# Earlier slot masks, a two-step hand-over of the dispatch tables, and a reordered projection loop

A Trainium2 kernel in raw Bass, reviewed for correctness before it was run.

## The reference

~~~python
import numpy as np
import jax
import jax.numpy as jnp
def _softmax(x, axis=-1):
    return jax.nn.softmax(x, axis=axis)
def _gelu(x):
    return jax.nn.gelu(x, approximate=True)
def _silu(x):
    return jax.nn.silu(x)
def _sigmoid(x):
    return jax.nn.sigmoid(x)
def _layernorm(x, axis=-1, eps=1e-05):
    m = jnp.mean(x, axis=axis, keepdims=True)
    v = jnp.var(x, axis=axis, keepdims=True)
    return (x - m) / jnp.sqrt(v + eps)
def _scatter_add(tgt, idx, src, axis=0):
    return tgt.at[idx].add(src)
def _segment_sum(src, seg, n):
    return jax.ops.segment_sum(src, seg, n)
kernel_name = 'mk_early_fusion_d1_tok_img1024_r4_6d58b0'
def setup_inputs(seed: int=0):
    np.random.seed(seed)
    _w = jnp.asarray
    def _rec_inputs():
        import jax
        import jax.numpy as jnp
        _rk = jax.random.key(seed)
        x = -0.00016672 + 0.999947 * jax.random.normal(jax.random.fold_in(_rk, 1), (64, 3, 96, 96), jnp.float32)
        txt = 0.00213415 + 1.41303 * jax.random.normal(jax.random.fold_in(_rk, 2), (64, 32, 256), jnp.float32)
        return (x, txt)
    x, txt = _rec_inputs()
    def _L0_tok_setup():
        import jax, jax.numpy as jnp
        import numpy as np
        EMBED_DIM = 256
        IMAGE_SIZE = 96
        CHANNELS = 3
        PATCH = 16
        NUM_PATCHES = (IMAGE_SIZE // PATCH) ** 2
        PATCH_DIM = PATCH * PATCH * CHANNELS
        def _patchify(x, patch):
            B, C, H, W = x.shape
            hp, wp = (H // patch, W // patch)
            x = x.reshape(B, C, hp, patch, wp, patch)
            x = x.transpose(0, 2, 4, 1, 3, 5)
            return x.reshape(B, hp * wp, C * patch * patch)
        key = jax.random.key(seed)
        k_x, k_w, k_b, k_cls, k_pos = jax.random.split(key, 5)
        x = jax.random.normal(k_x, (64, CHANNELS, IMAGE_SIZE, IMAGE_SIZE), dtype=jnp.float32)
        W = jax.random.normal(k_w, (EMBED_DIM, PATCH_DIM), dtype=jnp.float32) / np.sqrt(PATCH_DIM)
        b = jax.random.normal(k_b, (EMBED_DIM,), dtype=jnp.float32) * 0.01
        cls_token = jax.random.normal(k_cls, (1, 1, EMBED_DIM), dtype=jnp.float32)
        pos_embedding = jax.random.normal(k_pos, (1, 1 + NUM_PATCHES, EMBED_DIM), dtype=jnp.float32)
        return {'x': x, 'W': W, 'b': b, 'cls_token': cls_token, 'pos_embedding': pos_embedding}
    _L0_tok_all = _L0_tok_setup()
    _L0_tok_in = {k: v for k, v in _L0_tok_all.items() if k in ('W', 'b', 'cls_token', 'pos_embedding')}
    del _L0_tok_all
    def _L0_attn_setup():
        import jax, jax.numpy as jnp
        import numpy as np
        key = jax.random.key(seed)
        ks = jax.random.split(key, 5)
        B, T, D = (4, 1024, 256)
        x = jax.random.normal(ks[0], (B, T, D), dtype=jnp.float32)
        Wqkv = jax.random.normal(ks[1], (D, 3 * D), dtype=jnp.float32) * D ** (-0.5)
        bqkv = jax.random.normal(ks[2], (3 * D,), dtype=jnp.float32) * 0.02
        Wout = jax.random.normal(ks[3], (D, D), dtype=jnp.float32) * D ** (-0.5)
        bout = jax.random.normal(ks[4], (D,), dtype=jnp.float32) * 0.02
        return {'x': x, 'Wqkv': Wqkv, 'bqkv': bqkv, 'Wout': Wout, 'bout': bout}
    _L0_attn_all = _L0_attn_setup()
    _L0_attn_in = {k: v for k, v in _L0_attn_all.items() if k in ('Wqkv', 'bqkv', 'Wout', 'bout')}
    del _L0_attn_all
    def _L0_ffn_setup():
        import math
        import jax, jax.numpy as jnp
        import numpy as np
        K = 2
        CAP_FACTOR = 1.0
        EPS = 1e-09
        key = jax.random.key(seed)
        ks = jax.random.split(key, 6)
        B, S, D, H, E = (4, 512, 256, 1024, 8)
        x = jax.random.normal(ks[0], (B, S, D), jnp.float32)
        wg = jax.random.normal(ks[1], (D, E), jnp.float32) * 0.02
        w1 = jax.random.normal(ks[2], (E, D, H), jnp.float32) * 0.02
        b1 = jnp.zeros((E, H), jnp.float32)
        w2 = jax.random.normal(ks[3], (E, H, D), jnp.float32) * 0.02
        b2 = jnp.zeros((E, D), jnp.float32)
        return {'x': x, 'wg': wg, 'w1': w1, 'b1': b1, 'w2': w2, 'b2': b2}
    _L0_ffn_all = _L0_ffn_setup()
    _L0_ffn_in = {k: v for k, v in _L0_ffn_all.items() if k in ('wg', 'w1', 'b1', 'w2', 'b2')}
    del _L0_ffn_all
    return {'x': x, 'txt': txt, 'L0_tok_W': _L0_tok_in['W'], 'L0_tok_b': _L0_tok_in['b'], 'L0_tok_cls_token': _L0_tok_in['cls_token'], 'L0_tok_pos_embedding': _L0_tok_in['pos_embedding'], 'L0_attn_Wqkv': _L0_attn_in['Wqkv'], 'L0_attn_bqkv': _L0_attn_in['bqkv'], 'L0_attn_Wout': _L0_attn_in['Wout'], 'L0_attn_bout': _L0_attn_in['bout'], 'L0_ffn_wg': _L0_ffn_in['wg'], 'L0_ffn_w1': _L0_ffn_in['w1'], 'L0_ffn_b1': _L0_ffn_in['b1'], 'L0_ffn_w2': _L0_ffn_in['w2'], 'L0_ffn_b2': _L0_ffn_in['b2']}
def reference(x, txt, L0_tok_W, L0_tok_b, L0_tok_cls_token, L0_tok_pos_embedding, L0_attn_Wqkv, L0_attn_bqkv, L0_attn_Wout, L0_attn_bout, L0_ffn_wg, L0_ffn_w1, L0_ffn_b1, L0_ffn_w2, L0_ffn_b2):
    import jax
    import jax.numpy as jnp
    def _L0_tok_ref(x, W, b, cls_token, pos_embedding):
        import jax, jax.numpy as jnp
        import numpy as np
        EMBED_DIM = 256
        IMAGE_SIZE = 96
        CHANNELS = 3
        PATCH = 16
        NUM_PATCHES = (IMAGE_SIZE // PATCH) ** 2
        PATCH_DIM = PATCH * PATCH * CHANNELS
        def _patchify(x, patch):
            B, C, H, W = x.shape
            hp, wp = (H // patch, W // patch)
            x = x.reshape(B, C, hp, patch, wp, patch)
            x = x.transpose(0, 2, 4, 1, 3, 5)
            return x.reshape(B, hp * wp, C * patch * patch)
        B = x.shape[0]
        patches = _patchify(x, PATCH)
        tokens = jnp.einsum('bnd,ed->bne', patches, W) + b
        cls = jnp.broadcast_to(cls_token, (B, 1, EMBED_DIM))
        out = jnp.concatenate([cls, tokens], axis=1)
        return out + pos_embedding
    def _L0_attn_ref(x, Wqkv, bqkv, Wout, bout):
        import jax, jax.numpy as jnp
        import numpy as np
        qkv = jnp.einsum('btd,de->bte', x, Wqkv) + bqkv
        q, k, v = jnp.split(qkv, 3, axis=-1)
        q = q / jnp.linalg.norm(q, axis=-1, keepdims=True)
        k = k / jnp.linalg.norm(k, axis=-1, keepdims=True)
        kv = jnp.sum(k * v, axis=-2, keepdims=True)
        out = q * kv
        return jnp.einsum('btd,de->bte', out, Wout) + bout
    def _L0_ffn_ref(x, wg, w1, b1, w2, b2):
        import math
        import jax, jax.numpy as jnp
        import numpy as np
        K = 2
        CAP_FACTOR = 1.0
        EPS = 1e-09
        B, S, D = x.shape
        E = wg.shape[1]
        xt = x.reshape(-1, D)
        N = xt.shape[0]
        cap = int(math.ceil(CAP_FACTOR * K * N / E))
        logits = xt.astype(jnp.float32) @ wg.astype(jnp.float32)
        scores = jax.nn.softmax(logits, axis=-1)
        gvals, gidx = jax.lax.top_k(scores, K)
        gvals = gvals / jnp.clip(gvals.sum(-1, keepdims=True), EPS)
        offset = jnp.zeros((E,), jnp.int32)
        pos_l, keep_l = ([], [])
        for kk in range(K):
            m = jax.nn.one_hot(gidx[:, kk], E, dtype=jnp.int32)
            loc = jnp.cumsum(m, axis=0) - 1 + offset[None, :]
            offset = offset + m.sum(axis=0)
            pos = jnp.take_along_axis(loc, gidx[:, kk:kk + 1], axis=1)[:, 0]
            keep = pos < cap
            pos_l.append(jnp.where(keep, pos, 0))
            keep_l.append(keep)
        pos = jnp.stack(pos_l, axis=1)
        keep = jnp.stack(keep_l, axis=1)
        gvals = gvals * keep
        e_flat = gidx.reshape(-1)
        p_flat = pos.reshape(-1)
        kmask = keep.reshape(-1).astype(x.dtype)
        x_rep = jnp.repeat(xt, K, axis=0)
        disp = jnp.zeros((E, cap, D), x.dtype).at[e_flat, p_flat].add(x_rep * kmask[:, None])
        h = jax.nn.gelu(jnp.einsum('ecd,edh->ech', disp, w1) + b1[:, None, :], approximate=False)
        y = jnp.einsum('ech,ehd->ecd', h, w2) + b2[:, None, :]
        yk = y[e_flat, p_flat]
        w = gvals.reshape(-1).astype(x.dtype)
        out = (yk * w[:, None]).reshape(N, K, D).sum(axis=1)
        return out.reshape(B, S, D)
    h = _L0_tok_ref(x, L0_tok_W, L0_tok_b, L0_tok_cls_token, L0_tok_pos_embedding)
    h = jnp.concatenate([h, txt], axis=1)
    h = h + _L0_attn_ref(_layernorm(h, axis=-1), L0_attn_Wqkv, L0_attn_bqkv, L0_attn_Wout, L0_attn_bout)
    h = h + _L0_ffn_ref(_layernorm(h, axis=-1), L0_ffn_wg, L0_ffn_w1, L0_ffn_b1, L0_ffn_w2, L0_ffn_b2)
    return h
_drawn_inputs = setup_inputs
def setup_inputs(seed=0):
    import zlib
    import numpy as np
    out = dict(_drawn_inputs(seed))
    spreads = {'L0_ffn_b1': (0.0, 0.436), 'L0_ffn_b2': (0.0, 0.1)}
    factors = {'L0_tok_b': 8.0, 'L0_attn_bqkv': 37.81, 'L0_attn_bout': 3.678}
    for name, (base, spread) in spreads.items():
        noise = np.random.default_rng([zlib.crc32(name.encode()), seed]).standard_normal(out[name].shape)
        drawn = base * np.exp(spread * noise) if base else spread * noise
        out[name] = jnp.asarray(drawn.astype(out[name].dtype))
    for name, factor in factors.items():
        out[name] = (out[name] * factor).astype(out[name].dtype)
    return out
~~~

## The kernel before

This version passed the check below.

Parts that the change does not touch are left out, as marked.

~~~python
from contextlib import ExitStack
import numpy as np
import concourse.bass as bass
from concourse import mybir
F32 = mybir.dt.float32
F16 = mybir.dt.float16
BF16 = mybir.dt.bfloat16
I32 = mybir.dt.int32
U32 = mybir.dt.uint32
ALU = mybir.AluOpType
ACT = mybir.ActivationFunctionType
AX = mybir.AxisListType.X
P = 128
B, C, IMG, PATCH = 64, 3, 96, 16
HP = IMG // PATCH
NPATCH = HP * HP
D = 256
ND = D // P
KD = C * PATCH * PATCH
NKT = KD // P
TXT = 32
SEQ = 1 + NPATCH + TXT
N = B * SEQ
G = 5
NG = -(-N // (P * G))
NT = NG * G
NPAD = NT * P
LAST = N - (NT - 1) * P
E, TOP, HID = 8, 2, 1024
CAP = -(-TOP * N // E)
NS = -(-CAP // P)
CH = 3
ST = NS // CH
NM = HID // P
XW = D + TOP
EPS = 1e-5
GATE_EPS = 1e-9
SCALE = 64.0
NOWHERE = 1000.0
BIG = 3.0e38
KEY = NS * E
def after(engine, sem, value):
    if not isinstance(value, int) or value > 0:
        engine.wait_ge(sem, value)
def there(i):
    return not isinstance(i, int) or 0 <= i < NT
def group_there(c):
# ... lines 48 to 50 left out
class Own:
    def __init__(self, engine, sem):
        self.engine, self.sem, self.base, self.n = engine, sem, 0, 0
    def step(self, base):
        self.base, self.n = base, 0
    def __call__(self, instruction):
        self.mark(instruction)
        self.wait()
    def mark(self, instruction):
        instruction.then_inc(self.sem, 1)
        self.n += 1
    def wait(self):
        self.engine.wait_ge(self.sem, self.base + self.n)
def build(nc, x, txt, tok_w, tok_b, cls, pos, wqkv, bqkv, wout, bout, wg, w1, b1, w2, b2, out):
    ctx = ExitStack()
    with ctx:
        def sb(name, shape, dt=F32):
            return ctx.enter_context(nc.sbuf_tensor(name, shape, dt))
        def sem(name):
            return ctx.enter_context(nc.semaphore(name))
        h_rows = nc.dram_tensor("h_rows", (NPAD, D), F32, kind="Internal").ap()
        x_rows = nc.dram_tensor("x_rows", (NPAD, XW), F32, kind="Internal").ap()
# ... lines 73 to 87 left out
        NTX = HP // 2
# ... lines 89 to 93 left out
        WR = ND * HID
        w1_raw = region_x[:, 0:WR].rearrange("p (k n) -> p k n", k=ND)
        w2_raw = region_x[:, WR:2 * WR].rearrange("p (k n) -> p k n", k=NM)
        XT = region_x.shape[1] // NTX
# ... lines 98 to 102 left out
        HW = NM * ST * P // 2
# ... lines 104 to 158 left out
        pick = sb("pick", [P, G, TOP * E], BF16)
        cum = sb("cum", [P, G + 1, TOP * E], BF16)
        ex = sb("ex", [P, G, E + 1])
        ssum = sb("ssum", [P, G])
        gp = sb("gp", [P, G, TOP])
        gt = sb("gt", [P, G])
        pm = sb("pm", [P, G, TOP * E])
        posn = sb("posn", [P, G, TOP])
        hi_i = sb("hi_i", [P, G, TOP], I32)
        lo_f = sb("lo_f", [P, G, TOP])
        bad = sb("bad", [P, G, TOP])
        key = sb("key", [P, G, TOP])
        hot_lo = sb("hot_lo", [P, G * TOP, P], BF16)
        hot_key = sb("hot_key", [P, G * TOP, KEY], BF16)
        hot_token = sb("hot_token", [P, G * TOP, 2, KEY], BF16)
        bkv_b = hot_lo[:, :, :].rearrange("p n c -> p (n c)").bitcast(F32)[:, 0:2 * D]
        kvb = [vs_flat, hot_token[:, :, :, :].rearrange("p n a k -> p (n a k)").bitcast(F32)[:, 0:2 * D]]
        cnt = sb("cnt", [P, TOP * E])
        t0 = sb("t0", [P, KEY])
        t1 = sb("t1", [P, KEY])
        ids = sb("ids", [P, KEY])
        tmp = sb("tmp", [P, KEY])
        from_i = sb("from_i", [P, KEY], U32)
        to_i = sb("to_i", [P, KEY], U32)
        from_e = sb("from_e", [P, 2, NS], U32)
        to_e = sb("to_e", [P, 2, NS], U32)
        b2_b = sb("b2_b", [P, 2, D])
        ws = sb("ws", [P, 2, NS])
        wtmp = sb("wtmp", [P, 2, NS])
        xt_h, xt_l = (v.rearrange("p s (k n) -> p s k n", k=ND) for v in (pat_h, pat_l))
        hf = x2_even[:, 0:3, :].rearrange("p t d -> p (t d)").rearrange("p (s n) -> p s n", s=2)
        b2w = sb("b2w", [P, 2, D])
        y_sb = sb("y_sb", [P, 3, D])
        bank = [ctx.enter_context(nc.psum_tensor(f"bank{k}", [P, 512], F32)) for k in range(8)]
        (raw_in, raw2_in, consts, qkv_hi, qkv_lo, pos_sum, row0_sum, txt_out, cls_out, pad_out,
         pool_own, dve_own, act_own) = (sem(n) for n in (
             "raw_in", "raw2_in", "consts", "qkv_hi", "qkv_lo", "pos_sum", "row0_sum", "txt_out", "cls_out",
             "pad_out", "pool_own", "dve_own", "act_own"))
        pos_in = [sem(f"pos_in{t}") for t in range(NTX)]
        row0_in = sem("row0_in")
        patch_out = [sem(f"patch_out{t}") for t in range(NTX)]
        x_in = [sem(f"x_in{t}") for t in range(NTX)]
        tk_patch, tk_turned, tk_hi, tk_lo, tk_prod, tk_row, b1_turned, b1_ok = (sem(n) for n in (
            "tk_patch", "tk_turned", "tk_hi", "tk_lo", "tk_prod", "tk_row", "b1_turned", "b1_ok"))
        (h_in, a_var, a_rstd, a_xn, a_turned, a_hi, a_lo, a_q, a_kv, a_qsq, a_v, a_rk, a_kvp, a_nq, a_acc, a_nqc) = (
            sem(n) for n in ("h_in", "a_var", "a_rstd", "a_xn", "a_turned", "a_hi", "a_lo", "a_q", "a_kv", "a_qsq",
                             "a_v", "a_rk", "a_kvp", "a_nq", "a_acc", "a_nqc"))
        kv_hi, kv_ready, rq_ready = (sem(n) for n in ("kv_hi", "kv_ready", "rq_ready"))
        (b_kvb, b_qk, b_qhi, b_qlo, b_prod, b_hb, b_h2, b_var, b_rstd, b_xn, b_turned, b_xt, b_logit, b_lg, b_pick,
         b_rank, b_ex_in, b_ex, b_w, b_hot, b_inv, out_in, rows_out_a) = (sem(n) for n in (
             "b_kvb", "b_qk", "b_qhi", "b_qlo", "b_prod", "b_hb", "b_h2", "b_var", "b_rstd", "b_xn", "b_turned",
             "b_xt", "b_logit", "b_lg", "b_pick", "b_rank", "b_ex_in", "b_ex", "b_w", "b_hot", "b_inv",
             "out_in", "rows_out_a"))
        w_out = sem("w_out")
        b_key = sem("b_key")
        rows_out = [rows_out_a, sem("rows_out_b")]
        pad2_out = sem("pad2_out")
        a_kvb, a_kvh, a_kvl = sem("a_kvb"), sem("a_kvh"), sem("a_kvl")
        counted, tables = sem("counted"), sem("tables")
        w1_in, w2_in, w1_hi, w1_lo, w2_hi, w2_lo, b2_in = (sem(n) for n in (
            "w1_in", "w2_in", "w1_hi", "w1_lo", "w2_hi", "w2_lo", "b2_in"))
        got = [[sem(f"got{s}_{g}") for g in range(CH)] for s in range(2)]
        (idx_ok, e_turned, e_xhi, e_xlo, e_up, e_gelu, e_hhi, e_hlo, e_down, e_y, added) = (sem(n) for n in (
            "idx_ok", "e_turned", "e_xhi", "e_xlo", "e_up", "e_gelu", "e_hhi", "e_hlo", "e_down", "e_y", "added"))
        def tile(region, i):
            return region[:, i, :] if isinstance(i, int) else region[:, bass.ds(i, 1), :].rearrange("p a d -> p (a d)")
        def gathered(e, s):
            return ((e - s) // 2 + 1) * ST * 16 if isinstance(e, int) else (e - s + 2) * (ST * 8)
        block = ctx.enter_context(nc.Block())
        NF = 2 * (2 + NTX * HP)
        NX = NTX * HP
        @block.sync
        def _(sp):
# ... lines 232 to 299 left out
            def weights_of(c):
                sp.wait_ge(b_w, c + 1)
                sp.dma_start(x_dst[:, bass.ds(c * G, G), D:XW], w_cols[:, :, :]).then_inc(w_out, 16)
            sp.nop().then_inc(w_out, 1)
            rows_of(0, 0)
            with sp.Fori(0, (NG - 1) // 2) as k:
# ... lines 306 to 327 left out
        def _(pool):
# ... lines 329 to 331 left out
            own(pool.affine_select(out=ident[:, :], in_=ident[:, :], compare_op=ALU.not_equal, fill=1.0,
                                   base=0, pattern=[[-1, P]], channel_multiplier=1))
            pool.memset(ones_h[:, :], 1.0)
            pool.memset(zero_h[:, :], 0.0)
            pool.memset(ones_f[:, :], 1.0)
            pool.memset(half[:, :], -0.5)
            pool.memset(minus[:, :], -1.0)
            pool.memset(eps[:, :], EPS)
            own(pool.memset(ones_b[:, :], 1.0))
            own(pool.affine_select(out=upper[:, :], in_=ones_b[:, :], compare_op=ALU.is_gt, fill=0.0,
                                   base=0, pattern=[[1, P]], channel_multiplier=-1))
            pool.iota(lane[:, :], [[1, P]], base=0, channel_multiplier=0, allow_small_or_imprecise_dtypes=True)
            pool.iota(keys[:, :], [[1, KEY]], base=-KEY, channel_multiplier=0, allow_small_or_imprecise_dtypes=True)
            pool.iota(slot[:, :].rearrange("p (e j) -> p e j", e=E), [[0, E], [P, NS]], base=0, channel_multiplier=1,
                      allow_small_or_imprecise_dtypes=True)
            pool.iota(tile_no[:, :], [[1, NT]], base=0, channel_multiplier=0, allow_small_or_imprecise_dtypes=True)
            pool.iota(number[:, :], [[1, 1]], base=0, channel_multiplier=1, allow_small_or_imprecise_dtypes=True)
            pool.iota(trash[:, :], [[1, 1]], base=N, channel_multiplier=1, allow_small_or_imprecise_dtypes=True)
            pool.iota(rev[:, :], [[-1, E]], base=E, channel_multiplier=0,
                      allow_small_or_imprecise_dtypes=True)
            pool.memset(cum[:, :, :], 0.0).then_inc(consts, 1)
            for t in range(NTX):
                pool.wait_ge(pos_in[t], 48 if t == 0 else 32)
                pool.tensor_tensor(pos_b[:, t], pos_b[:, t], tokb_b.unsqueeze(1).to_broadcast([P, HP, D]), ALU.add).then_inc(pos_sum, 1)
                if t == 0:
                    pool.wait_ge(row0_in, 32)
                    pool.tensor_tensor(cls_b, cls_b, pos0_b, ALU.add).then_inc(row0_sum, 1)
            ind_2 = ind.rearrange("p i (r b) -> p i r b", r=2)
            pool.memset(ind, 1.0)
            own(pool.memset(ind_t, 1.0))
            own(pool.affine_select(out=ind_2, in_=ind_2, compare_op=ALU.is_ge, fill=0.0, base=-P,
                                   pattern=[[P, NT + 1], [0, 2], [-SEQ, B]], channel_multiplier=1))
            own(pool.affine_select(out=ind_2, in_=ind_2, compare_op=ALU.is_ge, fill=0.0, base=P + SEQ - 1,
                                   pattern=[[-P, NT + 1], [0, 2], [SEQ, B]], channel_multiplier=-1))
            for s in range(2):
                part = ind_t[s * B:(s + 1) * B, :]
                own(pool.affine_select(out=part, in_=part, compare_op=ALU.is_ge, fill=0.0, base=0,
                                       pattern=[[1, NPAD]], channel_multiplier=-SEQ))
                own(pool.affine_select(out=part, in_=part, compare_op=ALU.is_ge, fill=0.0, base=SEQ - 1,
                                       pattern=[[-1, NPAD]], channel_multiplier=SEQ))
            pool.nop().then_inc(consts, 1)
            def group_scale(c):
                pool.wait_ge(a_var, c + 1)
                pool.tensor_tensor(rstd[:, :], veps[:, :], half[:, 0:G], ALU.pow).then_inc(a_rstd, 1)
            def low_kvp(i, s):
                pool.wait_ge(a_kvh, i + 1)
                after(pool, a_acc, i - 1)
                pool.tensor_tensor(kvp_l[:, s, :], kvp[:, s, :], kvp_h[:, s, :], ALU.subtract).then_inc(a_kvl, 1)
            def project(c, half_0):
                for t in range(G):
# ... lines 382 to 400 left out
            own(pool.tensor_tensor(rq[:, :], nq[:, :], half[:, :], ALU.pow))
            pool.tensor_scalar(rq[:, :], rq[:, :], 1.0 / SCALE, None, ALU.mult).then_inc(rq_ready, 1)
            def low_qk(i, s):
                pool.wait_ge(b_qhi, i + 1)
                after(pool, b_prod, i - 1)
                pool.tensor_tensor(xl[:, s, :], sq[:, s, :], xh[:, s, :], ALU.subtract).then_inc(b_qlo, 1)
            def attend(c, half_0, base):
                own.step(base)
                for t in range(G):
# ... lines 410 to 417 left out
            PA = 2 * G
            n1 = own.n
            low_qk(0, 0)
            low_qk(1, 1)
            attend(0, 0, n1)
            with pool.Fori(0, (NG - 3) // 2) as k:
                attend(k * 2 + 1, 1, k * 2 * PA + (n1 + PA))
                attend(k * 2 + 2, 0, k * 2 * PA + (n1 + 2 * PA))
            attend(NG - 2, 1, n1 + (NG - 2) * PA)
            attend(NG - 1, 0, n1 + (NG - 1) * PA)
            n1 += NG * PA
            def pull(e, s):
                apart(pool)
                for j in range(NS):
                    m = min(P, CAP - j * P)
                    pool.indirect_dma_start(out=rows[s][0:m, j, :], out_offset=None, in_=x_rows,
                                            in_offset=bass.IndirectOffsetOnAxis(ap=from_e[0:m, s, j:j + 1], axis=0)
                                            ).then_inc(got[s][j // ST], 16)
            pool.wait_ge(tables, 1)
            pool.tensor_copy(from_e[:, 0, :], from_i[:, 0:NS])
            own.step(n1)
            own(pool.tensor_copy(to_e[:, 0, :], to_i[:, 0:NS]))
            pool.wait_ge(rows_out[0], 16 * (NG - NG // 2))
            pool.wait_ge(rows_out[1], 16 * (NG // 2))
            pool.wait_ge(w_out, 16 * NG + 1)
            pull(0, 0)
            pool.wait_ge(out_in, 16 * NG)
            pool.wait_ge(pad2_out, 16)
            n2 = n1 + own.n
            def expert(e, s, last):
                if not last:
                    after(pool, e_turned, e * NS)
                    after(pool, added, e * NS * 16)
                    pool.tensor_copy(from_e[:, 1 - s, :], from_i[:, bass.ds((e + 1) * NS, NS)])
                    own(pool.tensor_copy(to_e[:, 1 - s, :], to_i[:, bass.ds((e + 1) * NS, NS)]))
                    pull(e + 1, 1 - s)
                for j in range(NS):
                    m = min(P, CAP - j * P)
                    pool.wait_ge(e_y, e * NS + j + 1)
                    after(pool, added, (e * NS + j) * 16)
                    apart(pool)
                    pool.indirect_dma_start(out=out, out_offset=bass.IndirectOffsetOnAxis(ap=to_e[0:m, s, j:j + 1], axis=0),
                                            in_=y_sb[0:m, j % 3, :], in_offset=None, compute_op=ALU.add
                                            ).then_inc(added, 16)
            own.step(n2)
            expert(0, 0, False)
            n3 = n2 + own.n
            with pool.Fori(0, (E - 2) // 2) as k:
                own.step(k * 2 + n3)
                expert(k * 2 + 1, 1, False)
                expert(k * 2 + 2, 0, False)
            expert(E - 1, 1, True)
            pool.wait_ge(added, 16 * NS * E)
        @block.scalar
        def _(act):
# ... lines 473 to 478 left out
            for r in (0, 32):
                act.dma_start(bq_raw[r:r + 1, :], bqkv[0:D].unsqueeze(0)).then_inc(raw2_in, 16)
            def gather_patches(s):
                if s % HP == 0:
# ... lines 483 to 642 left out
        def _(dve):
            own = Own(dve, dve_own)
            own(dve.memset(bq_raw, 0.0))
            dve.nop().then_inc(qkv_lo, 1)
            def low(f):
                act_done = f + 1
# ... lines 649 to 651 left out
                if step < 2:
                    o = tokw_l[:, 3 * part:3 * part + 3, step * P:(step + 1) * P]
                    i1 = tokw_h[:, 3 * part:3 * part + 3, step * P:(step + 1) * P]
                    dve.scalar_tensor_tensor(o, src.rearrange("p (k n) -> p k n", k=3), SCALE, i1,
                                             ALU.mult, ALU.subtract).then_inc(tk_lo, 1)
                else:
                    s = step - 2
                    after(dve, tk_prod, s - 1)
                    cut = slice(part * 3 * P, (part + 1) * 3 * P)
                    dve.tensor_tensor(pat_l[:, s % 2, cut], src, pat_h[:, s % 2, cut], ALU.subtract).then_inc(tk_lo, 1)
            def row(s):
                t, w = s // HP, s % HP
# ... lines 664 to 672 left out
            for s in range(NX):
# ... lines 674 to 676 left out
                if s == NX - 5:
                    dve.scalar_tensor_tensor(wo_l[:, :, :], wo_raw, SCALE, wo_h[:, :, :], ALU.mult, ALU.subtract)
                    dve.scalar_tensor_tensor(bq_hl[32:33, :], bq_raw[32:33, :], SCALE, bq_hl[32:33, :],
                                             ALU.mult, ALU.subtract).then_inc(qkv_lo, 1)
                if s + 2 < NX:
                    low(2 * (s + 2) + 4)
                    low(2 * (s + 2) + 5)
                row(s)
            def split_w1(e, s):
                dve.wait_ge(w1_hi, e + 1)
                dve.scalar_tensor_tensor(w1l[s], w1_raw, SCALE, w1h[s], ALU.mult, ALU.subtract).then_inc(w1_lo, 1)
            def split_w2(e, s):
                dve.wait_ge(w2_hi, e + 1)
                dve.scalar_tensor_tensor(w2l[s], w2_raw, SCALE, w2h[s], ALU.mult, ALU.subtract).then_inc(w2_lo, 1)
            split_w1(0, 0)
            split_w2(0, 0)
            def statistics(c, ts):
# ... lines 694 to 696 left out
                for t in ts:
                    last = dve.bn_stats(stats[:, t, :], tile(h_all, c * G + t))
                return last
            def variance(last):
                own(last)
# ... lines 702 to 704 left out
                own(last)
                dve.tensor_scalar(veps[:, :], mv[:, :, 1], EPS, None, ALU.add).then_inc(a_var, 1)
            def normal(i, t, s):
                after(dve, a_turned, i - 1)
                dve.tensor_scalar(xn[:, s, :], tile(h_all, i), mv[:, t, 0:1], rstd[:, t:t + 1],
                                  ALU.subtract, ALU.mult).then_inc(a_xn, 1)
            def low_x(i, s):
                dve.wait_ge(a_hi, i + 1)
                after(dve, a_q, i - 1)
                dve.tensor_tensor(xl[:, s, :], bank[s][:, 0:D], xh[:, s, :], ALU.subtract).then_inc(a_lo, 1)
            def project(c, half_0, base):
                own.step(base)
                for t in range(G):
                    i = c * G + t
                    s = (half_0 + t) % 2
                    if there(i + 1):
                        low_x(i + 1, 1 - s)
                    if there(i - 1):
                        product(i - 1, (t - 1) % G, 1 - s)
                    if there(i + 2):
                        if t == 3:
                            dve.wait_ge(a_rstd, c + 2)
                        normal(i + 2, (t + 2) % G, s)
                    dve.wait_ge(a_kv, i + 1)
                    after(dve, a_kvp, i - 1)
                    dve.tensor_tensor(kvb[s], bank[4 + s][:, 0:2 * D], bkv_b, ALU.add).then_inc(a_kvb, 1)
                    if t < 3 and there(i + G):
                        last = statistics(c + 1, ((0, 1), (2, 3), (4,))[t])
                        if t == 2:
                            variance(last)
            def product(i, t, s):
                dve.wait_ge(a_rk, i + 1)
                after(dve, a_kvl, i - 1)
                dve.scalar_tensor_tensor(kvp[:, s, :], kvb[s][:, 0:D], rk[:, t:t + 1], kvb[s][:, D:2 * D],
                                         ALU.mult, ALU.mult).then_inc(a_kvp, 1)
            variance(statistics(0, range(G)))
# ... lines 741 to 745 left out
            PP = 2
# ... lines 747 to 757 left out
            dve.scalar_tensor_tensor(kv_hl[B:2 * B, :], bank[6][B:2 * B, 0:D], 1.0 / SCALE, kv_hl[B:2 * B, :],
                                     ALU.mult, ALU.subtract).then_inc(kv_ready, 1)
            dve.wait_ge(rq_ready, 1)
            def multiply_qk(i, s):
                dve.wait_ge(b_kvb, i + 1)
                after(dve, b_qlo, i - 1)
                dve.tensor_tensor(sq[:, s, :], bank[s][:, 0:D], tile(q_all, i), ALU.mult).then_inc(b_qk, 1)
            def attend(c, half_0, base):
                own.step(base)
                for t in range(G):
# ... lines 768 to 793 left out
            def one_hots(n, c):
# ... lines 795 to 797 left out
                if n == 0:
                    dve.wait_ge(b_inv, c * G + 1)
                two = slice(t * TOP, (t + 1) * TOP)
                if n % 2 == 0:
                    dve.tensor_tensor(hot_lo[:, two, :], lane[:, :].unsqueeze(1).to_broadcast([P, TOP, P]),
                                      lo_f[:, t, :].unsqueeze(2).to_broadcast([P, TOP, P]), ALU.is_equal)
                else:
                    dve.tensor_tensor(hot_key[:, two, :], keys[:, :].unsqueeze(1).to_broadcast([P, TOP, KEY]),
                                      key[:, t, :].unsqueeze(2).to_broadcast([P, TOP, KEY]), ALU.is_equal).then_inc(b_hot, 1)
            def own_and(instruction, n, c):
                own.mark(instruction)
                one_hots(n, c)
                own.wait()
            def is_last(c):
                return isinstance(c, int) and c == NG - 1
            def first_choice(c):
# ... lines 814 to 819 left out
            def second_choice(c):
                own(dve.scalar_tensor_tensor(lg2[:, :, :], pick[:, :, 0:E], -BIG, lg[:, :, :], ALU.mult, ALU.add))
                own(dve.tensor_reduce(m12[:, :, 1:2], lg2[:, :, :], AX, ALU.max))
                own(dve.tensor_tensor(same[:, :, :], lg2[:, :, :], m12[:, :, 1:2].to_broadcast([P, G, E]), ALU.is_equal))
                own(dve.tensor_tensor(same[:, :, :], same[:, :, :], rev[:, :].unsqueeze(1).to_broadcast([P, G, E]), ALU.mult))
                own(dve.tensor_reduce(er[:, :, 1:2], same[:, :, :], AX, ALU.max))
                own(dve.tensor_tensor(pick[:, :, E:2 * E], same[:, :, :], er[:, :, 1:2].to_broadcast([P, G, E]), ALU.is_equal))
            def count_choices(c):
                if is_last(c):
                    own(dve.memset(pick[LAST:P, G - 1, :], 0.0))
                own.mark(dve.tensor_copy(cum[:, 0, :], cum[:, G, :]))
                dve.tensor_tensor(ex[:, :, 0:E], lg[:, :, :], m12[:, :, 0:1].to_broadcast([P, G, E]), ALU.subtract)
                own.wait()
                for t in range(G):
                    add = dve.tensor_tensor(cum[:, t + 1, :], cum[:, t, :], pick[:, t, :], ALU.add)
                    if t == 0:
                        own.mark(add)
                        dve.tensor_tensor(ex[:, :, E:E + 1], m12[:, :, 1:2], m12[:, :, 0:1], ALU.subtract).then_inc(b_ex_in, 1)
                        own.wait()
                    elif t + 1 < G:
                        own(add)
                add.then_inc(b_pick, 1)
            def places(c):
                dve.wait_ge(b_rank, c + 1)
                own(dve.tensor_tensor(pm[:, :, :], bank[5][:, 0:G * TOP * E].rearrange("p (t k) -> p t k", t=G),
                                      pick[:, :, :], ALU.mult))
                own(dve.tensor_reduce(posn[:, :, :], pm[:, :, :].rearrange("p t (k e) -> p t k e", k=TOP), AX, ALU.add))
                own(dve.tensor_scalar(posn[:, :, 1:2], posn[:, :, 1:2], -1.0, CAP - 1.0, ALU.mult, ALU.add))
                dve.tensor_scalar(hi_i[:, :, :], posn[:, :, :], -(P - 1) / 2, 1.0 / P, ALU.add, ALU.mult)
                own(dve.tensor_scalar(bad[:, :, :], posn[:, :, :], CAP - 0.5, None, ALU.is_gt))
                dve.scalar_tensor_tensor(lo_f[:, :, :], hi_i[:, :, :], -float(P), posn[:, :, :], ALU.mult, ALU.add)
                own(dve.scalar_tensor_tensor(key[:, :, :], er[:, :, :], -float(NS), hi_i[:, :, :], ALU.mult, ALU.add))
                own(dve.scalar_tensor_tensor(bad[:, :, :], posn[:, :, :], -0.5, bad[:, :, :], ALU.is_lt, ALU.add))
                own(dve.scalar_tensor_tensor(key[:, :, :], bad[:, :, :], NOWHERE, key[:, :, :], ALU.mult, ALU.add))
                if is_last(c):
                    own(dve.memset(key[LAST:P, G - 1, :], NOWHERE))
            def gate_weights(c):
                dve.wait_ge(b_ex, c + 1)
                own_and(dve.tensor_reduce(ssum[:, :], ex[:, :, 0:E], AX, ALU.add), 0, c)
                own_and(dve.reciprocal(gp[:, :, 0], ssum[:, :]), 1, c)
                own_and(dve.tensor_tensor(gp[:, :, 1], gp[:, :, 0], ex[:, :, E], ALU.mult), 2, c)
                own_and(dve.tensor_tensor(gt[:, :], gp[:, :, 0], gp[:, :, 1], ALU.add), 3, c)
                own_and(dve.tensor_scalar(gt[:, :], gt[:, :], GATE_EPS, None, ALU.max), 4, c)
                own(dve.reciprocal(gt[:, :], gt[:, :]))
                dve.wait_ge(w_out, c * 16 + 1)
                dve.tensor_tensor(w_cols[:, :, :], gp[:, :, :], gt[:, :].unsqueeze(2).to_broadcast([P, G, TOP]), ALU.mult).then_inc(b_w, 1)
            dve.wait_ge(b_hb, NT)
            multiply_qk(0, 0)
            multiply_qk(1, 1)
            n2 = n1 + own.n
            attend(0, 0, n2)
            n2 += own.n
            attend(1, 1, n2)
            n2 += own.n
            AG = G + 29
            with dve.Fori(1, (NG - 1) // 2) as k:
                attend(k * 2, 0, (k - 1) * 2 * AG + n2)
                assert own.n == AG, own.n
                attend(k * 2 + 1, 1, (k - 1) * 2 * AG + (n2 + AG))
            n3 = n2 + (NG - 3) * AG
            for c in range(NG - 1, NG + 2):
                attend(c, c % 2, n3)
                n3 += own.n
            own.step(n3)
            for n in range(5, 2 * G):
                one_hots(n, NG - 1)
            dve.wait_ge(counted, 1)
            own(dve.tensor_copy(cnt[:, :], bank[6][:, 0:TOP * E]))
            def count(k):
                return cnt[:, k * E:(k + 1) * E].unsqueeze(2).to_broadcast([P, E, NS])
            def ej(v):
                return v[:, :].rearrange("p (e j) -> p e j", e=E)
            own(dve.tensor_tensor(ej(t0), ej(slot), count(0), ALU.is_lt))
            own(dve.scalar_tensor_tensor(t0[:, :], slot[:, :], CAP - 0.5, t0[:, :], ALU.is_lt, ALU.mult))
            own(dve.tensor_scalar(tmp[:, :], slot[:, :], -1.0, CAP - 1.0, ALU.mult, ALU.add))
            own(dve.tensor_tensor(ej(t1), ej(tmp), count(1), ALU.is_lt))
            own(dve.scalar_tensor_tensor(t1[:, :], tmp[:, :], -0.5, t1[:, :], ALU.is_gt, ALU.mult))
            own(dve.tensor_tensor(tmp[:, :], t0[:, :], t1[:, :], ALU.mult))
            own(dve.tensor_tensor(t1[:, :], t1[:, :], tmp[:, :], ALU.subtract))
            for k, v in enumerate((ids, tmp)):
                own(dve.tensor_scalar(v[:, :], bank[7][:, 2 * k * KEY:(2 * k + 1) * KEY], float(P), None, ALU.mult))
                own(dve.tensor_tensor(v[:, :], bank[7][:, (2 * k + 1) * KEY:(2 * k + 2) * KEY], v[:, :], ALU.add))
            own(dve.tensor_tensor(ids[:, :], ids[:, :], t0[:, :], ALU.mult))
            own(dve.tensor_tensor(tmp[:, :], tmp[:, :], t1[:, :], ALU.mult))
            own(dve.tensor_tensor(ids[:, :], ids[:, :], tmp[:, :], ALU.add))
            own(dve.tensor_copy(from_i[:, :], ids[:, :]))
            own(dve.tensor_tensor(tmp[:, :], t0[:, :], t1[:, :], ALU.add))
            own(dve.tensor_scalar(tmp[:, :], tmp[:, :], -1.0, 1.0, ALU.mult, ALU.add))
            own(dve.scalar_tensor_tensor(ids[:, :], tmp[:, :], trash[:, 0:1], ids[:, :], ALU.mult, ALU.add))
            dve.tensor_copy(to_i[:, :], ids[:, :]).then_inc(tables, 1)
            n4 = own.base + own.n
            def split_rows(e, s, g, js):
                u, v = e * CH + g, (s + g) % 2
                for j in js:
                    m = min(P, CAP - (g * ST + j) * P)
                    dve.wait_ge(e_xhi, u * ST + j + 1)
                    if j == 0:
                        after(dve, e_up, (u - 1) * NM)
                    dve.tensor_tensor(xt_l[:, v, :, j * P:j * P + m],
                                      bank[(s + g * ST + j) % 2][:, 0:D].rearrange("p (k n) -> p k n", k=ND)[:, :, 0:m],
                                      xt_h[:, v, :, j * P:j * P + m], ALU.subtract).then_inc(e_xlo, 1)
            def expert(e, s, last, base):
                own.step(base)
                for g in range(CH):
                    w = min(ST * P, CAP - g * ST * P)
                    u = e * CH + g
                    v = (s + g) % 2
                    nxt = (e, s, g + 1) if g + 1 < CH else None if last else (e + 1, 1 - s, 0)
                    for m in range(NM):
                        k = u * NM + m
# ... lines 930 to 934 left out
                        dve.tensor_tensor(hid_l[v][:, m, 0:w], hf[:, m % 2, 0:w], hid_h[v][:, m, 0:w],
                                          ALU.subtract).then_inc(e_hlo, 1)
                    if nxt:
                        split_rows(*nxt, (0, 1))
# ... lines 939 to 964 left out
            EO = 4 + NS
# ... lines 966 to 973 left out
        def _(pe):
# ... lines 975 to 1078 left out
            def spread(i, s):
                after(pe, b_qk, i - 1)
                rhs = ind_t[:, i * P:(i + 1) * P] if isinstance(i, int) else ind_t[:, bass.ds(i * P, P)]
                for k in range(ND):
                    last = pe.matmul(bank[s][:, k * P:(k + 1) * P], kv_hl[:, k * P:(k + 1) * P], rhs,
                                     start=True, stop=True)
                last.then_inc(b_kvb, 1)
            def ranks(c):
                pe.wait_ge(b_pick, c + 1)
                dst = bank[5][:, 0:G * TOP * E]
                pe.matmul(dst, upper[:, :], pick[:, :, :].rearrange("p t k -> p (t k)"), start=True, stop=False)
                pe.matmul(dst, ones_b[:, :], cum[:, 0:G, :].rearrange("p t k -> p (t k)"),
                          start=False, stop=True).then_inc(b_rank, 1)
            def invert(c, ts):
                for t in ts:
                    pe.wait_ge(b_key, c * G + t + 1)
                    for n in range(t * TOP, (t + 1) * TOP):
                        k = n % TOP
                        last = pe.matmul(bank[7][:, 2 * k * KEY:2 * (k + 1) * KEY], hot_lo[:, n, :],
                                         hot_token[:, n, :, :].rearrange("p a k -> p (a k)"),
                                         start=False, stop=False, skip_group_check=True)
                    if isinstance(c, int) and c == NG - 1 and t == G - 1:
                        last = add_zeros(bank[7][:, 0:2 * TOP * KEY], 2 * TOP * KEY, False)
                    last.then_inc(b_inv, 1)
            def attend(c, half_0):
                for t in range(G):
                    i = c * G + t
                    s = (half_0 + t) % 2
                    if there(i + 2):
                        spread(i + 2, s)
                    if there(i):
                        pe.wait_ge(b_qlo, i + 1)
                        after(pe, b_h2, i - 1)
# ... lines 1112 to 1118 left out
                    if there(i - 2):
# ... lines 1120 to 1124 left out
                        last.then_inc(b_turned, 1)
                    if there(i - 3):
                        u = (t - 3) % G
                        pe.wait_ge(b_xt, i - 2)
# ... lines 1129 to 1133 left out
                        last.then_inc(b_logit, 1)
                    if t >= 3 and group_there(c - 2):
                        invert(c - 2, (0, 1) if t == 3 else (2, 3, 4))
            add_zeros(bank[7][:, 0:2 * TOP * KEY], 2 * TOP * KEY, True).then_inc(b_inv, 1)
            spread(0, 0)
            spread(1, 1)
            attend(0, 0)
            attend(1, 1)
            with pe.Fori(1, (NG - 1) // 2) as k:
                attend(k * 2, 0)
                attend(k * 2 + 1, 1)
            for c in range(NG - 1, NG + 2):
                attend(c, c % 2)
            pe.matmul(bank[6][:, 0:TOP * E], ones_b[:, :], cum[:, G, :], start=True, stop=True).then_inc(counted, 1)
            pe.wait_ge(tables, 1)
            up = [2, 3, 4, 7]
            def turn_rows(e, s, g, js):
                for j in js:
                    m = min(P, CAP - (g * ST + j) * P)
                    k = (e * CH + g) * ST + j
                    if j == 0:
                        pe.wait_ge(got[s][g], gathered(e, s))
                    after(pe, e_xlo, k - 1)
                    for kk in range(ND):
                        last = pe.transpose(bank[(s + g * ST + j) % 2][:, kk * P:kk * P + m],
                                            rows[s][0:m, g * ST + j, kk * P:(kk + 1) * P], ident[0:m, 0:m])
                    last.then_inc(e_turned, 1)
            def expert(e, s, last_one):
                for g in range(CH):
                    w = min(ST * P, CAP - g * ST * P)
                    u = e * CH + g
                    v = (s + g) % 2
# ... lines 1166 to 1200 left out
_INS = ["x", "txt", "L0_tok_W", "L0_tok_b", "L0_tok_cls_token", "L0_tok_pos_embedding", "L0_attn_Wqkv", "L0_attn_bqkv",
        "L0_attn_Wout", "L0_attn_bout", "L0_ffn_wg", "L0_ffn_w1", "L0_ffn_b1", "L0_ffn_w2", "L0_ffn_b2"]
def kernel(**inputs):
# ... lines 1204 to 1207 left out
    for name in _INS:
        a = np.ascontiguousarray(inputs[name])
        arrays[f"in_{name}"] = a
        args.append(nc.dram_tensor(f"in_{name}", a.shape, mybir.dt.from_np(a.dtype), kind="ExternalInput").ap())
    out = nc.dram_tensor("out_rows", (N + P, D), F32, kind="ExternalOutput").ap()
# ... lines 1213 to 1216 left out
~~~

## The change

The change shortens the serial stretch between routing and the first expert. The per-expert totals are multiplied into spare columns of PSUM bank 5 right after the last group's ranks. The Vector engine compares them with the slot numbers while placing that group, and Pool builds the occupancy masks and the trash-row offsets while the inversion finishes. The gather table is published before the scatter table, so the first expert's rows can be fetched sooner. In the projection loop, the normalisation of tile i+2 is issued ahead of the key-value product of tile i-1.

~~~diff
--- before.py
+++ after.py
@@ -172,13 +172,16 @@
         hot_key = sb("hot_key", [P, G * TOP, KEY], BF16)
         hot_token = sb("hot_token", [P, G * TOP, 2, KEY], BF16)
         bkv_b = hot_lo[:, :, :].rearrange("p n c -> p (n c)").bitcast(F32)[:, 0:2 * D]
         kvb = [vs_flat, hot_token[:, :, :, :].rearrange("p n a k -> p (n a k)").bitcast(F32)[:, 0:2 * D]]
-        cnt = sb("cnt", [P, TOP * E])
-        t0 = sb("t0", [P, KEY])
-        t1 = sb("t1", [P, KEY])
+        t01 = sb("t01", [P, TOP, KEY])
+        t0, t1 = t01[:, 0, :], t01[:, 1, :]
+        in_cap = sb("in_cap", [P, KEY])
+        slot_r = sb("slot_r", [P, KEY])
+        spill = sb("spill", [P, KEY])
         ids = sb("ids", [P, KEY])
         tmp = sb("tmp", [P, KEY])
+        tok2 = sb("tok2", [P, TOP, KEY])
         from_i = sb("from_i", [P, KEY], U32)
         to_i = sb("to_i", [P, KEY], U32)
         from_e = sb("from_e", [P, 2, NS], U32)
         to_e = sb("to_e", [P, 2, NS], U32)
@@ -213,8 +216,9 @@
         b_key = sem("b_key")
         rows_out = [rows_out_a, sem("rows_out_b")]
         pad2_out = sem("pad2_out")
         a_kvb, a_kvh, a_kvl = sem("a_kvb"), sem("a_kvh"), sem("a_kvl")
+        counts_ok, masks_ok = sem("counts_ok"), sem("masks_ok")
         counted, tables = sem("counted"), sem("tables")
         w1_in, w2_in, w1_hi, w1_lo, w2_hi, w2_lo, b2_in = (sem(n) for n in (
             "w1_in", "w2_in", "w1_hi", "w1_lo", "w2_hi", "w2_lo", "b2_in"))
         got = [[sem(f"got{s}_{g}") for g in range(CH)] for s in range(2)]
@@ -341,12 +345,14 @@
             own(pool.affine_select(out=upper[:, :], in_=ones_b[:, :], compare_op=ALU.is_gt, fill=0.0,
                                    base=0, pattern=[[1, P]], channel_multiplier=-1))
             pool.iota(lane[:, :], [[1, P]], base=0, channel_multiplier=0, allow_small_or_imprecise_dtypes=True)
             pool.iota(keys[:, :], [[1, KEY]], base=-KEY, channel_multiplier=0, allow_small_or_imprecise_dtypes=True)
-            pool.iota(slot[:, :].rearrange("p (e j) -> p e j", e=E), [[0, E], [P, NS]], base=0, channel_multiplier=1,
-                      allow_small_or_imprecise_dtypes=True)
+            own(pool.iota(slot[:, :].rearrange("p (e j) -> p e j", e=E), [[0, E], [P, NS]], base=0, channel_multiplier=1,
+                          allow_small_or_imprecise_dtypes=True))
             pool.iota(tile_no[:, :], [[1, NT]], base=0, channel_multiplier=0, allow_small_or_imprecise_dtypes=True)
             pool.iota(number[:, :], [[1, 1]], base=0, channel_multiplier=1, allow_small_or_imprecise_dtypes=True)
+            own(pool.tensor_scalar(in_cap[:, :], slot[:, :], CAP - 0.5, None, ALU.is_lt))
+            own(pool.tensor_scalar(slot_r[:, :], slot[:, :], -1.0, CAP - 1.0, ALU.mult, ALU.add))
             pool.iota(trash[:, :], [[1, 1]], base=N, channel_multiplier=1, allow_small_or_imprecise_dtypes=True)
             pool.iota(rev[:, :], [[-1, E]], base=E, channel_multiplier=0,
                       allow_small_or_imprecise_dtypes=True)
             pool.memset(cum[:, :, :], 0.0).then_inc(consts, 1)
@@ -432,16 +438,26 @@
                     m = min(P, CAP - j * P)
                     pool.indirect_dma_start(out=rows[s][0:m, j, :], out_offset=None, in_=x_rows,
                                             in_offset=bass.IndirectOffsetOnAxis(ap=from_e[0:m, s, j:j + 1], axis=0)
                                             ).then_inc(got[s][j // ST], 16)
+            pool.wait_ge(counts_ok, 1)
+            own.step(n1)
+            for k in range(TOP):
+                own(pool.tensor_tensor(t01[:, k, :], t01[:, k, :], in_cap[:, :], ALU.mult))
+            own(pool.tensor_tensor(tmp[:, :], t0, t1, ALU.mult))
+            own(pool.tensor_tensor(t1, t1, tmp[:, :], ALU.subtract))
+            own(pool.tensor_tensor(tmp[:, :], t0, t1, ALU.add))
+            own(pool.tensor_tensor(tmp[:, :], tmp[:, :], trash[:, :].to_broadcast([P, KEY]), ALU.mult))
+            own(pool.tensor_tensor(spill[:, :], trash[:, :].to_broadcast([P, KEY]), tmp[:, :], ALU.subtract))
+            pool.nop().then_inc(masks_ok, 1)
             pool.wait_ge(tables, 1)
-            pool.tensor_copy(from_e[:, 0, :], from_i[:, 0:NS])
-            own.step(n1)
-            own(pool.tensor_copy(to_e[:, 0, :], to_i[:, 0:NS]))
+            own(pool.tensor_copy(from_e[:, 0, :], from_i[:, 0:NS]))
             pool.wait_ge(rows_out[0], 16 * (NG - NG // 2))
             pool.wait_ge(rows_out[1], 16 * (NG // 2))
             pool.wait_ge(w_out, 16 * NG + 1)
             pull(0, 0)
+            pool.wait_ge(tables, 2)
+            own(pool.tensor_copy(to_e[:, 0, :], to_i[:, 0:NS]))
             pool.wait_ge(out_in, 16 * NG)
             pool.wait_ge(pad2_out, 16)
             n2 = n1 + own.n
             def expert(e, s, last):
@@ -718,14 +734,14 @@
                     i = c * G + t
                     s = (half_0 + t) % 2
                     if there(i + 1):
                         low_x(i + 1, 1 - s)
-                    if there(i - 1):
-                        product(i - 1, (t - 1) % G, 1 - s)
                     if there(i + 2):
                         if t == 3:
                             dve.wait_ge(a_rstd, c + 2)
                         normal(i + 2, (t + 2) % G, s)
+                    if there(i - 1):
+                        product(i - 1, (t - 1) % G, 1 - s)
                     dve.wait_ge(a_kv, i + 1)
                     after(dve, a_kvp, i - 1)
                     dve.tensor_tensor(kvb[s], bank[4 + s][:, 0:2 * D], bkv_b, ALU.add).then_inc(a_kvb, 1)
                     if t < 3 and there(i + G):
@@ -840,11 +856,20 @@
                         own(add)
                 add.then_inc(b_pick, 1)
             def places(c):
                 dve.wait_ge(b_rank, c + 1)
+                if is_last(c):
+                    dve.wait_ge(counted, 1)
                 own(dve.tensor_tensor(pm[:, :, :], bank[5][:, 0:G * TOP * E].rearrange("p (t k) -> p t k", t=G),
                                       pick[:, :, :], ALU.mult))
                 own(dve.tensor_reduce(posn[:, :, :], pm[:, :, :].rearrange("p t (k e) -> p t k e", k=TOP), AX, ALU.add))
+                if is_last(c):
+                    for k, number_of in ((0, slot), (1, slot_r)):
+                        of = bank[5][:, (G * TOP + k) * E:(G * TOP + k + 1) * E]
+                        last = dve.tensor_tensor(t01[:, k, :].rearrange("p (e j) -> p e j", e=E),
+                                                 number_of[:, :].rearrange("p (e j) -> p e j", e=E),
+                                                 of.unsqueeze(2).to_broadcast([P, E, NS]), ALU.is_lt)
+                    last.then_inc(counts_ok, 1)
                 own(dve.tensor_scalar(posn[:, :, 1:2], posn[:, :, 1:2], -1.0, CAP - 1.0, ALU.mult, ALU.add))
                 dve.tensor_scalar(hi_i[:, :, :], posn[:, :, :], -(P - 1) / 2, 1.0 / P, ALU.add, ALU.mult)
                 own(dve.tensor_scalar(bad[:, :, :], posn[:, :, :], CAP - 0.5, None, ALU.is_gt))
                 dve.scalar_tensor_tensor(lo_f[:, :, :], hi_i[:, :, :], -float(P), posn[:, :, :], ALU.mult, ALU.add)
@@ -882,31 +907,18 @@
                 n3 += own.n
             own.step(n3)
             for n in range(5, 2 * G):
                 one_hots(n, NG - 1)
-            dve.wait_ge(counted, 1)
-            own(dve.tensor_copy(cnt[:, :], bank[6][:, 0:TOP * E]))
-            def count(k):
-                return cnt[:, k * E:(k + 1) * E].unsqueeze(2).to_broadcast([P, E, NS])
-            def ej(v):
-                return v[:, :].rearrange("p (e j) -> p e j", e=E)
-            own(dve.tensor_tensor(ej(t0), ej(slot), count(0), ALU.is_lt))
-            own(dve.scalar_tensor_tensor(t0[:, :], slot[:, :], CAP - 0.5, t0[:, :], ALU.is_lt, ALU.mult))
-            own(dve.tensor_scalar(tmp[:, :], slot[:, :], -1.0, CAP - 1.0, ALU.mult, ALU.add))
-            own(dve.tensor_tensor(ej(t1), ej(tmp), count(1), ALU.is_lt))
-            own(dve.scalar_tensor_tensor(t1[:, :], tmp[:, :], -0.5, t1[:, :], ALU.is_gt, ALU.mult))
-            own(dve.tensor_tensor(tmp[:, :], t0[:, :], t1[:, :], ALU.mult))
-            own(dve.tensor_tensor(t1[:, :], t1[:, :], tmp[:, :], ALU.subtract))
-            for k, v in enumerate((ids, tmp)):
-                own(dve.tensor_scalar(v[:, :], bank[7][:, 2 * k * KEY:(2 * k + 1) * KEY], float(P), None, ALU.mult))
-                own(dve.tensor_tensor(v[:, :], bank[7][:, (2 * k + 1) * KEY:(2 * k + 2) * KEY], v[:, :], ALU.add))
-            own(dve.tensor_tensor(ids[:, :], ids[:, :], t0[:, :], ALU.mult))
-            own(dve.tensor_tensor(tmp[:, :], tmp[:, :], t1[:, :], ALU.mult))
-            own(dve.tensor_tensor(ids[:, :], ids[:, :], tmp[:, :], ALU.add))
-            own(dve.tensor_copy(from_i[:, :], ids[:, :]))
-            own(dve.tensor_tensor(tmp[:, :], t0[:, :], t1[:, :], ALU.add))
-            own(dve.tensor_scalar(tmp[:, :], tmp[:, :], -1.0, 1.0, ALU.mult, ALU.add))
-            own(dve.scalar_tensor_tensor(ids[:, :], tmp[:, :], trash[:, 0:1], ids[:, :], ALU.mult, ALU.add))
+            dve.wait_ge(b_inv, NG * G + 1)
+            own(dve.tensor_scalar(tok2[:, :, :], bank[7][:, 0:2 * TOP * KEY].rearrange("p (c a k) -> p c a k", c=TOP, a=2)[:, :, 0, :],
+                                  float(P), None, ALU.mult))
+            own(dve.tensor_tensor(tok2[:, :, :], bank[7][:, 0:2 * TOP * KEY].rearrange("p (c a k) -> p c a k", c=TOP, a=2)[:, :, 1, :],
+                                  tok2[:, :, :], ALU.add))
+            dve.wait_ge(masks_ok, 1)
+            own(dve.tensor_tensor(tok2[:, :, :], tok2[:, :, :], t01[:, :, :], ALU.mult))
+            own(dve.tensor_tensor(ids[:, :], tok2[:, 0, :], tok2[:, 1, :], ALU.add))
+            dve.tensor_copy(from_i[:, :], ids[:, :]).then_inc(tables, 1)
+            own(dve.tensor_tensor(ids[:, :], ids[:, :], spill[:, :], ALU.add))
             dve.tensor_copy(to_i[:, :], ids[:, :]).then_inc(tables, 1)
             n4 = own.base + own.n
             def split_rows(e, s, g, js):
                 u, v = e * CH + g, (s + g) % 2
@@ -1088,8 +1100,11 @@
                 dst = bank[5][:, 0:G * TOP * E]
                 pe.matmul(dst, upper[:, :], pick[:, :, :].rearrange("p t k -> p (t k)"), start=True, stop=False)
                 pe.matmul(dst, ones_b[:, :], cum[:, 0:G, :].rearrange("p t k -> p (t k)"),
                           start=False, stop=True).then_inc(b_rank, 1)
+                if isinstance(c, int) and c == NG - 1:
+                    pe.matmul(bank[5][:, G * TOP * E:(G + 1) * TOP * E], ones_b[:, :], cum[:, G, :],
+                              start=True, stop=True).then_inc(counted, 1)
             def invert(c, ts):
                 for t in ts:
                     pe.wait_ge(b_key, c * G + t + 1)
                     for n in range(t * TOP, (t + 1) * TOP):
@@ -1143,10 +1158,9 @@
                 attend(k * 2, 0)
                 attend(k * 2 + 1, 1)
             for c in range(NG - 1, NG + 2):
                 attend(c, c % 2)
-            pe.matmul(bank[6][:, 0:TOP * E], ones_b[:, :], cum[:, G, :], start=True, stop=True).then_inc(counted, 1)
-            pe.wait_ge(tables, 1)
+            pe.wait_ge(tables, 2)
             up = [2, 3, 4, 7]
             def turn_rows(e, s, g, js):
                 for j in js:
                     m = min(P, CAP - (g * ST + j) * P)
~~~

## The check

The check is the build for the chip, then a run in the instruction-level simulator with its race detector on. The run must end, and the outputs must be finite and agree with the reference within bounds. The ways it can end:

A. it passes
B. a data race: two accesses to the same memory (SBUF, PSUM or DRAM) that nothing orders, a PSUM bank conflict among them
C. a semaphore race: a wait that different increments can meet, or an increment or clear that is not ordered with a wait and can change what the wait sees
D. deadlock or hang: instructions wait on each other for ever, whether the build finds the cycle, the simulator stops, or the run times out
E. NaN or inf turns up in an output or on the way
F. wrong values: finite, but they differ from the reference by more than the check allows
G. a read of memory that was never written or still holds another tile's data, or an access out of bounds
H. the build refuses the kernel: no space, an operand or instruction that the hardware rules do not allow, or a check of the builder such as low-precision accumulation
I. the chip stops the program with an error

## The review, before the run

Sizes: N=4416, NG=7, G=5, NT=35, CAP=1104, NS=9, KEY=72.

**Bank 5.** `ranks(6)` fills columns 0:80 and signals `b_rank`. It then writes columns 80:96 with a fresh `start=True` and signals `counted`. `places(6)` waits for both before its first read of the bank, so PE and DVE do not meet there. The Trainium skill's PSUM page says a first matmul clears written-bits over the bank but not data. The rank group is already stopped, so columns 0:80 survive. `spread` already puts two `start=True` outputs in one bank. `cum[:, G, :]` is covered by the `b_pick` wait. `c` is a Python int in both new branches, because groups from NG-1 on are unrolled. Later PE use of the bank waits for `tables` 2.

**Bank 7.** The old `counted` wait also proved the inversion finished. Its replacement is `b_inv >= NG*G+1 = 36`: one increment from the opening `add_zeros` and 35 from `invert`. The last one is PE's final instruction in the attend phase. The `(c a k)` view with c=2, a=2 gives offsets 0, 72, 144 and 216, as before.

**t01, tmp, spill.** DVE writes both halves of `t01`. The second carries `counts_ok` and the first completes before it in order. Pool waits, then every step goes through `own`. The `nop` raising `masks_ok` follows a completed wait, so a sequencer increment is safe there. DVE touches `t01` and `spill` only after `masks_ok`. Pool's attend phase is over by then, so no cycle forms.

**Counts.** Pool's extra start-up `own` calls are inside `n1`. The tail has 7 mask steps and 2 copies, so `n2 = n1 + 9`, computed from `own.n`. DVE adds no `own` inside the looped groups, so `AG` holds. `n4` follows `own.base + own.n`.

**tables.** DVE raises it twice in order. Pool gathers after 1 and copies `to_e` after 2; PE waits for 2. A hidden waiter on 1 would now run beside only the `ids` addition and the `to_i` copy.

**Values.** `slot < CAP-0.5` equals `CAP-1-slot > -0.5`, so one `in_cap` serves both masks. `trash - trash*(t0+t1)` equals the old `(1-t0-t1)*trash`. All are integers below 2^24, exact in fp32. Unoccupied slots still gather row 0 and scatter to row N+p.

**Start-up.** `slot` is awaited before `in_cap` and `slot_r` read it; both finish before the `cum` memset raises `consts`. `trash` is written long before Pool reads it.

**Same-engine reuse of ids.** `from_i` is copied from `ids` without a DVE wait, then `ids` is overwritten in place. This is write-after-read on an in-order engine. The skill's VectorE page reports stale data for read-after-write without a semaphore, which the code guards with `own`. The `a_kvp` wait before the `kvb` write may guard a similar reuse, so some doubt remains about the detector.

**Projection order.** `product(i-1)` reads the other `kvb` half from the one written next, and the `a_kvp >= i-1` wait is still met. The `a_turned` wait in `normal(i+2)` should already be implied by `low_x(i+1)`. At t=3, however, DVE now waits for `a_rstd` c+2 before issuing product 5c+2. Pool must therefore run `group_scale(c+1)` before `low_kvp(5c+2)`. Its variance input is ready at the end of t=2, so that order is natural, but Pool's loop body is not shown. This place deserves the least trust: the opposite order would deadlock.

**Space.** SBUF grows by about 1.4 KB per partition in a kernel that aliases buffers heavily. Two more semaphores leave the total below the 256 on the core, of which some are reserved.

Chances: A 0.73, B 0.08, C 0.02, D 0.08, E 0.01, F 0.03, G 0.01, H 0.04, I 0.00.

Forecast: A.

## The result

The version passed the check.

## An earlier try

An earlier version of this change failed with a data race:

~~~text
PsumBankConflict: PSUM bank conflict (core 0): DVE READ(bank5) and the earlier PE WRITE(bank5) both use PSUM bank 5, partitions 0-31, and nothing orders them: the earlier instruction is PE instruction #1851 and engine DVE is only synchronized with PE instructions through #1850. Two engines may not access one 2048-byte PSUM bank within the same 32-partition quadrant at the same time, reads included and whether or not their bytes overlap (here partitions 0-127 on PE and 0-127 on DVE): the bank is one single-ported RAM per partition and the hardware does not arbitrate. On trn2 the NEFF runs to completion and NRT reports TRAINIUM_NC_ERROR_TYPE_PSUM_COLLISION (NRT_EXEC_COMPLETED_WITH_ERR, code 1004), a colliding read can return corrupted data and a colliding Activation or DVE write is mostly dropped; measured for every pairing of a PE write, an Activation read or write and a DVE read or write in one block, clean across quadrants and across banks. Order the two with a semaphore wait, or put them on different banks. (neuron-cc's scheduler fences such pairs, in a pass concourse does not run; Tile serializes the accesses to each PSUM bank.)
[cut]
~~~

From that version to this one:

~~~diff
--- before.py
+++ after.py
@@ -851,23 +851,24 @@
                     if t == 0:
                         own.mark(add)
                         dve.tensor_tensor(ex[:, :, E:E + 1], m12[:, :, 1:2], m12[:, :, 0:1], ALU.subtract).then_inc(b_ex_in, 1)
                         own.wait()
                     elif t + 1 < G:
                         own(add)
                 add.then_inc(b_pick, 1)
             def places(c):
                 dve.wait_ge(b_rank, c + 1)
+                if is_last(c):
+                    dve.wait_ge(counted, 1)
                 own(dve.tensor_tensor(pm[:, :, :], bank[5][:, 0:G * TOP * E].rearrange("p (t k) -> p t k", t=G),
                                       pick[:, :, :], ALU.mult))
                 own(dve.tensor_reduce(posn[:, :, :], pm[:, :, :].rearrange("p t (k e) -> p t k e", k=TOP), AX, ALU.add))
                 if is_last(c):
-                    dve.wait_ge(counted, 1)
                     for k, number_of in ((0, slot), (1, slot_r)):
                         of = bank[5][:, (G * TOP + k) * E:(G * TOP + k + 1) * E]
                         last = dve.tensor_tensor(t01[:, k, :].rearrange("p (e j) -> p e j", e=E),
                                                  number_of[:, :].rearrange("p (e j) -> p e j", e=E),
                                                  of.unsqueeze(2).to_broadcast([P, E, NS]), ALU.is_lt)
                     last.then_inc(counts_ok, 1)
                 own(dve.tensor_scalar(posn[:, :, 1:2], posn[:, :, 1:2], -1.0, CAP - 1.0, ALU.mult, ALU.add))
                 dve.tensor_scalar(hi_i[:, :, :], posn[:, :, :], -(P - 1) / 2, 1.0 / P, ALU.add, ALU.mult)
                 own(dve.tensor_scalar(bad[:, :, :], posn[:, :, :], CAP - 0.5, None, ALU.is_gt))
~~~

## Which parts matter

Each of these was run through the same check:

- the change without its part at lines 1092 to 1148 (from `def invert(c, ts):`) of the kernel before: deadlocked ("DeadlockException: Deadlock detected! / simulate(): machine quiescent with 48 timeline(s) still parked — deadlock: /   core 0 I-1001: parked on DeviceAcquire { device: Engine { engine: Pool, component: WAIT_STAGE }, role: OTHER, parts: DeviceParts { mask: 65535, mode: 0 } }")

## Why

**Bank 5 in the last group decides the result.** `ranks(6)` writes columns 0:80 and raises `b_rank`. Its next statement writes columns 80:96 of the same bank and raises `counted`. In `places`, `dve.wait_ge(counted, 1)` stands before the `pm` product, which is DVE's first read of bank 5 for that group.

The earlier try had the same wait two instructions lower, just ahead of the `is_lt` comparisons. It was there soon enough for the columns that need it, but too late for the bank. DVE read columns 0:80 while PE could still be writing 80:96. The tool reported "DVE READ(bank5) and the earlier PE WRITE(bank5) both use PSUM bank 5" and said that DVE was synchronised only through the preceding PE instruction. That fits `b_rank` covering the rank matmul and not the count matmul. The printed difference between that version and this one is this one moved line.

**The place of the count matmul is load-bearing too.** One run left out the part at lines 1092 to 1148, which holds the new matmul in `ranks`, the removal of the old one and the change of PE's `tables` wait from 1 to 2. It deadlocked, and the shown code gives this cycle:
- DVE is the waiter. In `places(6)`, `dve.wait_ge(counted, 1)` comes before `key` is written for group 6.
- PE holds the signal. `invert(6, …)`, called from `attend(8)`, waits on `b_key`. The old `counted` matmul stands after the whole attend loop, so PE reaches it only later.

The lines that raise `b_key` are left out. It must follow the keys that `places(6)` computes, and that closes the cycle. The one timeline printed belongs to Pool, whose `pool.wait_ge(counts_ok, 1)` would be starved by the same stall; the message names the parked instruction only as I-1001. In the passing version `counted` directly follows `b_rank` on PE, so nothing from `places(6)` stands between them.

**Bank 7.** The old `counted` wait also showed that the inversion was over. `dve.wait_ge(b_inv, NG * G + 1)` now does so: 1 from the opening `add_zeros` and 35 from `invert` make 36. A wait for 35 would have let DVE read bank 7 while the last tile was still in flight (not run).

**Masks and tables.** Pool starts after `counts_ok`, runs each step through `own`, and raises `masks_ok`. DVE waits for `masks_ok` before it reads `t01` and `spill`. `tables` rises twice on DVE. Pool copies `from_i` after 1 and `to_i` after 2. Had `to_e` been copied after 1, Pool could have read `to_i` before its write (not run).

**Values.** For integer slots `slot < CAP - 0.5` and `CAP - 1 - slot > -0.5` are the same test, so `in_cap` serves both masks. `trash - tmp` reproduces the former trash term in exact fp32 integers.

**Projection order.** At t = 3 DVE now waits for `a_rstd` c+2 before product 5c+2. Its input `a_var` is raised at the end of t = 2. If Pool ran `low_kvp(5c+2)` before `group_scale(c+1)`, the two engines would wait on each other. Pool's loop is left out, so the passing run is what excludes that order.

**Not settled:** no run separates the effects of the projection swap, the early `tables` increment or the shared `in_cap`. The hidden lines were not read.

## On a chip

The Trainium skill's PSUM page says a collision in one bank and quadrant is not arbitrated on the chip and gives a status-1004 error, wrong data or both; the passing run shows no such pair left under the detector. The overwrite of `ids` right after the copy to `from_i`, with no DVE wait between them, rests on in-order execution of one engine. No chip run is shown for either.

## The review in hindsight

The forecast was right. The deciding step was "`places(6)` waits for both before its first read of the bank, so PE and DVE do not meet there". It judged bank 5 as a whole instead of by columns, and the earlier try shows that this is exactly the distinction that separates a race from a pass. The count of 36 for `b_inv` was also sound.

There is one real gap. The review checked the `masks_ok` hand-over for a cycle, but did not do the same for `counted`, a new wait inside `places` that stands ahead of the keys `invert(6, …)` needs. The run with the PE part left out deadlocked, which this cycle explains, though the message does not name the wait. The shown code closes the point in one step: the `counted` matmul comes directly after the `b_rank` matmul on PE.

"This place deserves the least trust" went to the projection order. Bank 5 was the more delicate spot, though Pool's hidden loop made the caution reasonable.

## What to carry to other kernels

When a new result is put into spare columns of a PSUM bank that another engine already reads, place the wait before that engine's first access to the bank that is not already ordered ahead of the write, not merely before the first use of the new columns, and check that the write itself waits for that engine's earlier accesses. When a wait is moved earlier on one engine, check whether its producer must move as well: nothing ahead of the producer may depend on work behind the wait. When a wait is removed, list everything it ordered by implication: here `counted` also covered the end of the bank 7 inversion and had to be replaced by an exact `b_inv` count.
